# Recurrent layer with routed experts: rotated expert pipeline on the tensor engine, two-matmul router logits, filler matmuls in the transpose phase, and a new split and order of early work

A Trainium2 kernel in raw Bass, reviewed for correctness before it was run.

## The reference

~~~python
import numpy as np
import jax
import jax.numpy as jnp
def _softmax(x, axis=-1):
    return jax.nn.softmax(x, axis=axis)
def _gelu(x):
    return jax.nn.gelu(x, approximate=True)
def _silu(x):
    return jax.nn.silu(x)
def _sigmoid(x):
    return jax.nn.sigmoid(x)
def _layernorm(x, axis=-1, eps=1e-05):
    m = jnp.mean(x, axis=axis, keepdims=True)
    v = jnp.var(x, axis=axis, keepdims=True)
    return (x - m) / jnp.sqrt(v + eps)
def _scatter_add(tgt, idx, src, axis=0):
    return tgt.at[idx].add(src)
def _segment_sum(src, seg, n):
    return jax.ops.segment_sum(src, seg, n)
kernel_name = 'mk_recurrent_d1_jaxref_r8_36e326'
def setup_inputs(seed: int=0):
    np.random.seed(seed)
    _w = jnp.asarray
    def _L0_attn_setup():
        import jax, jax.numpy as jnp
        import numpy as np
        B, T, D_IN, D = (16, 256, 128, 128)
        LN_EPS = 1e-05
        def _lru_forward(x, W_in, b_in, params_log, W_mid, b_mid, w1_w, w1_b, w2_w, w2_b, ln_g, ln_b):
            u = jnp.einsum('btd,edh->ebth', x, W_in) + b_in[:, None, None, :]
            in_r, in_i, o = (u[0], u[1], u[2])
            p = jnp.exp(params_log)
            nu, theta, gamma = (p[0], p[1], p[2])
            lam = jnp.exp(jax.lax.complex(-nu, theta))
            uc = jax.lax.complex(gamma * in_r, gamma * in_i)
            f = jnp.broadcast_to(lam, uc.shape)
            def combine(a, b):
                fa, ua = a
                fb, ub = b
                return (fa * fb, fb * ua + ub)
            _, h = jax.lax.associative_scan(combine, (f, uc), axis=1)
            hidden = jnp.concatenate([h[:, -1, :].real, h[:, -1, :].imag], axis=-1)[None]
            hri = jnp.stack([h.real, h.imag])
            out2 = jnp.einsum('ebtd,edh->ebth', hri, W_mid) + b_mid[:, None, None, :]
            out = out2[0] - out2[1] + o
            y = jax.nn.gelu(out @ w1_w + w1_b, approximate=False)
            y = y @ w2_w + w2_b + out
            mean = jnp.mean(y, axis=-1, keepdims=True)
            var = jnp.var(y, axis=-1, keepdims=True)
            y = (y - mean) * jax.lax.rsqrt(var + LN_EPS) * ln_g + ln_b
            return (y, hidden)
        def _reference_tuple_inner(x, W_in, b_in, params_log, W_mid, b_mid, w1_w, w1_b, w2_w, w2_b, ln_g, ln_b):
            return _lru_forward(x, W_in, b_in, params_log, W_mid, b_mid, w1_w, w1_b, w2_w, w2_b, ln_g, ln_b)
        key = jax.random.key(seed)
        ks = jax.random.split(key, 13)
        s_in = 1.0 / np.sqrt(D_IN)
        s_d = 1.0 / np.sqrt(D)
        x = jax.random.normal(ks[0], (B, T, D_IN), jnp.float32)
        W_in = jax.random.uniform(ks[1], (3, D_IN, D), jnp.float32, -s_in, s_in)
        b_in = jax.random.uniform(ks[2], (3, D), jnp.float32, -s_in, s_in)
        r_min, r_max = (0.9, 0.999)
        u1 = jax.random.uniform(ks[3], (D,), jnp.float32)
        u2 = jax.random.uniform(ks[4], (D,), jnp.float32)
        nu_log = jnp.log(-0.5 * jnp.log(u1 * (r_max ** 2 - r_min ** 2) + r_min ** 2))
        theta_log = jnp.log(u2 * 2.0 * np.pi)
        lam_abs = jnp.exp(-jnp.exp(nu_log))
        gamma_log = jnp.log(jnp.sqrt(1.0 - lam_abs ** 2))
        params_log = jnp.stack([nu_log, theta_log, gamma_log])
        W_mid = jax.random.uniform(ks[5], (2, D, D), jnp.float32, -s_d, s_d)
        b_mid = jax.random.uniform(ks[6], (2, D), jnp.float32, -s_d, s_d)
        w1_w = jax.random.uniform(ks[7], (D, D), jnp.float32, -s_d, s_d)
        w1_b = jax.random.uniform(ks[8], (D,), jnp.float32, -s_d, s_d)
        w2_w = jax.random.uniform(ks[9], (D, D), jnp.float32, -s_d, s_d)
        w2_b = jax.random.uniform(ks[10], (D,), jnp.float32, -s_d, s_d)
        ln_g = jnp.ones((D,), jnp.float32)
        ln_b = jnp.zeros((D,), jnp.float32)
        return {'x': x, 'W_in': W_in, 'b_in': b_in, 'params_log': params_log, 'W_mid': W_mid, 'b_mid': b_mid, 'w1_w': w1_w, 'w1_b': w1_b, 'w2_w': w2_w, 'w2_b': w2_b, 'ln_g': ln_g, 'ln_b': ln_b}
    _L0_attn_in = _L0_attn_setup()
    def _L0_ffn_setup():
        import jax, jax.numpy as jnp
        import numpy as np
        D = 128
        H = 512
        E = 8
        B, N = (2, 256)
        key = jax.random.key(seed)
        ks = jax.random.split(key, 5)
        x = jax.random.normal(ks[0], (B, N, D), dtype=jnp.float32)
        W1 = jax.random.normal(ks[1], (E, D, H), dtype=jnp.float32) / np.sqrt(D)
        W2 = jax.random.normal(ks[2], (E, H, D), dtype=jnp.float32) / np.sqrt(H)
        Wg = jax.random.normal(ks[3], (D, E), dtype=jnp.float32) / np.sqrt(D)
        bg = jax.random.normal(ks[4], (E,), dtype=jnp.float32) * 0.01
        return {'x': x, 'W1': W1, 'W2': W2, 'Wg': Wg, 'bg': bg}
    _L0_ffn_in = _L0_ffn_setup()
    _d = {'L0_attn_x': _L0_attn_in['x'], 'L0_attn_W_in': _L0_attn_in['W_in'], 'L0_attn_b_in': _L0_attn_in['b_in'], 'L0_attn_params_log': _L0_attn_in['params_log'], 'L0_attn_W_mid': _L0_attn_in['W_mid'], 'L0_attn_b_mid': _L0_attn_in['b_mid'], 'L0_attn_w1_w': _L0_attn_in['w1_w'], 'L0_attn_w1_b': _L0_attn_in['w1_b'], 'L0_attn_w2_w': _L0_attn_in['w2_w'], 'L0_attn_w2_b': _L0_attn_in['w2_b'], 'L0_attn_ln_g': _L0_attn_in['ln_g'], 'L0_attn_ln_b': _L0_attn_in['ln_b'], 'L0_ffn_W1': _L0_ffn_in['W1'], 'L0_ffn_W2': _L0_ffn_in['W2'], 'L0_ffn_Wg': _L0_ffn_in['Wg'], 'L0_ffn_bg': _L0_ffn_in['bg']}
    _x0 = _d['L0_attn_x']
    _d['L0_attn_x'] = jax.random.normal(jax.random.fold_in(jax.random.key(seed), 1), (16, 256, 128), dtype=_x0.dtype)
    del _x0
    return _d
def reference(L0_attn_x, L0_attn_W_in, L0_attn_b_in, L0_attn_params_log, L0_attn_W_mid, L0_attn_b_mid, L0_attn_w1_w, L0_attn_w1_b, L0_attn_w2_w, L0_attn_w2_b, L0_attn_ln_g, L0_attn_ln_b, L0_ffn_W1, L0_ffn_W2, L0_ffn_Wg, L0_ffn_bg):
    def _L0_attn_ref(x, W_in, b_in, params_log, W_mid, b_mid, w1_w, w1_b, w2_w, w2_b, ln_g, ln_b):
        import jax, jax.numpy as jnp
        import numpy as np
        B, T, D_IN, D = (16, 256, 128, 128)
        LN_EPS = 1e-05
        def _lru_forward(x, W_in, b_in, params_log, W_mid, b_mid, w1_w, w1_b, w2_w, w2_b, ln_g, ln_b):
            u = jnp.einsum('btd,edh->ebth', x, W_in) + b_in[:, None, None, :]
            in_r, in_i, o = (u[0], u[1], u[2])
            p = jnp.exp(params_log)
            nu, theta, gamma = (p[0], p[1], p[2])
            lam = jnp.exp(jax.lax.complex(-nu, theta))
            uc = jax.lax.complex(gamma * in_r, gamma * in_i)
            f = jnp.broadcast_to(lam, uc.shape)
            def combine(a, b):
                fa, ua = a
                fb, ub = b
                return (fa * fb, fb * ua + ub)
            _, h = jax.lax.associative_scan(combine, (f, uc), axis=1)
            hidden = jnp.concatenate([h[:, -1, :].real, h[:, -1, :].imag], axis=-1)[None]
            hri = jnp.stack([h.real, h.imag])
            out2 = jnp.einsum('ebtd,edh->ebth', hri, W_mid) + b_mid[:, None, None, :]
            out = out2[0] - out2[1] + o
            y = jax.nn.gelu(out @ w1_w + w1_b, approximate=False)
            y = y @ w2_w + w2_b + out
            mean = jnp.mean(y, axis=-1, keepdims=True)
            var = jnp.var(y, axis=-1, keepdims=True)
            y = (y - mean) * jax.lax.rsqrt(var + LN_EPS) * ln_g + ln_b
            return (y, hidden)
        def _reference_tuple_inner(x, W_in, b_in, params_log, W_mid, b_mid, w1_w, w1_b, w2_w, w2_b, ln_g, ln_b):
            return _lru_forward(x, W_in, b_in, params_log, W_mid, b_mid, w1_w, w1_b, w2_w, w2_b, ln_g, ln_b)
        return _reference_tuple_inner(x, W_in, b_in, params_log, W_mid, b_mid, w1_w, w1_b, w2_w, w2_b, ln_g, ln_b)[0]
    def _L0_ffn_ref(x, W1, W2, Wg, bg):
        import jax, jax.numpy as jnp
        import numpy as np
        D = 128
        H = 512
        E = 8
        B, N = (2, 256)
        b, n, d = x.shape
        e = Wg.shape[1]
        xf = x.reshape(b * n, d)
        logits = xf @ Wg + bg
        one_hot = jax.nn.one_hot(jnp.argmax(logits, axis=-1), e, dtype=x.dtype)
        h = jax.nn.gelu(jnp.einsum('td,edh->eth', xf, W1), approximate=True)
        y = jnp.einsum('eth,ehd->etd', h, W2)
        out = jnp.einsum('etd,te->td', y, one_hot)
        return out.reshape(b, n, d)
    x = L0_attn_x
    xn = _layernorm(x, axis=-1)
    s = _L0_attn_ref(xn, L0_attn_W_in, L0_attn_b_in, L0_attn_params_log, L0_attn_W_mid, L0_attn_b_mid, L0_attn_w1_w, L0_attn_w1_b, L0_attn_w2_w, L0_attn_w2_b, L0_attn_ln_g, L0_attn_ln_b)
    g = _silu(_L0_ffn_ref(xn, L0_ffn_W1, L0_ffn_W2, L0_ffn_Wg, L0_ffn_bg))
    x = x + s * g
    return x
_drawn_inputs = setup_inputs
def setup_inputs(seed=0):
    import zlib
    import numpy as np
    out = dict(_drawn_inputs(seed))
    spreads = {'L0_attn_ln_g': (1.0, 0.2), 'L0_attn_ln_b': (0.0, 0.1)}
    factors = {'L0_attn_w1_b': 6.279}
    for name, (base, spread) in spreads.items():
        noise = np.random.default_rng([zlib.crc32(name.encode()), seed]).standard_normal(out[name].shape)
        drawn = base * np.exp(spread * noise) if base else spread * noise
        out[name] = jnp.asarray(drawn.astype(out[name].dtype))
    for name, factor in factors.items():
        out[name] = (out[name] * factor).astype(out[name].dtype)
    return out
~~~

## The kernel before

This version passed the check below.

Parts that the change does not touch are left out, as marked.

~~~python
from contextlib import ExitStack
import concourse.bass as bass
from concourse import mybir
P = 128
F32 = mybir.dt.float32
F32R = mybir.dt.float32r
BF16 = mybir.dt.bfloat16
I32 = mybir.dt.int32
ALU = mybir.AluOpType
ACT = mybir.ActivationFunctionType
AX_X = mybir.AxisListType.X
CH = 4
EPS = 1e-5
TWO_PI = 6.283185307179586
TWO_PI_HI = 6.28125
TWO_PI_LO = TWO_PI - TWO_PI_HI
def lru_moe(nc, x, W_small, columns, rows, W1, W2, Wg, bg, out):
    B, T, D = x.shape
    _, E, H = W1.shape
    NB = B * T // (P * CH)
    NT = NB * CH
    K = T // CH
    HALF = NB // 2
    BPH = B // 2
    COLS = BPH * K
    HC = H // P
    NTILE = NT + E - 1
    NTOK = B * T
    RW = D + 4
    RING = 4
    NBLK = 2 * CH
    HEAD = 10
    ROUNDS = (NTILE - 1 - HEAD) // RING
    WCH = H
    NWCH = E * H // WCH
    UP_DMA = 4
    ACT_J = CH // 2
    XB = 4
    PAIRS = NB // 2
    assert D == P and K * 2 == P and H == 512 and E == 8 and NB == 8 and HEAD % RING == 2
    xs_dram = nc.dram_tensor("sorted_rows", (NTILE * P, RW), F32, kind="Internal").ap()
    gate_dram = nc.dram_tensor("gate_rows", (NTOK + RING * P, D), F32, kind="Internal").ap()
    ctx = ExitStack()
    with ctx:
        def sb(name, shape, dt=F32):
            return ctx.enter_context(nc.sbuf_tensor(name, shape, dt))
        def sem(name):
            return ctx.enter_context(nc.semaphore(name))
        bank = [ctx.enter_context(nc.psum_tensor(f"bank{i}", [P, 512], F32)) for i in range(8)]
        x_sb = sb("x_sb", [P, NB, CH, D])
        xn = sb("xn", [P, NT, RW])
        x_h = sb("x_h", [P, CH, NB * P], F32R)
        x_l = sb("x_l", [P, CH, NB * P], F32R)
        w_small = sb("w_small", [P, 7, D])
        wi, wm, w1s, w2s = w_small[:, 0:3, :], w_small[:, 3:5, :], w_small[:, 5, :], w_small[:, 6, :]
        wg = sb("wg", [P, E])
        wg_h = sb("wg_h", [P, E], F32R)
        wg_l = sb("wg_l", [P, E], F32R)
        up_h = sb("up_h", [P, E * H], F32R)
        up_l = sb("up_l", [P, E * H], F32R)
        down_w = sb("down_w", [P, E * H])
        cols_sb = sb("cols_sb", [P, 10])
        plog, bin_c, bmid_c = cols_sb[:, 0:3], cols_sb[:, 3:6], cols_sb[:, 6:8]
        w1b_c, w2b_c = cols_sb[:, 8:9], cols_sb[:, 9:10]
        g_row = sb("g_row", [P, D])
        b_row = sb("b_row", [P, D])
        bg_row = sb("bg_row", [P, E])
        ident = sb("ident", [P, P])
        tri = sb("tri", [P, P], BF16)
        ones_b = sb("ones_b", [P, P], BF16)
        neg_half = sb("neg_half", [P, HALF])
        eps_c = sb("eps_c", [P, 1])
        e_minus = sb("e_minus", [P, E])
        tile_at = sb("tile_at", [P, NTILE])
        pexp = sb("pexp", [P, 3])
        mag = sb("mag", [P, 2])
# ... lines 77 to 140 left out
        wtmp = part(1536, 2, CH + 1, D)
        lg = part(2816, NT, E)
        posm = part(2816, E, NT)
        cand = part(3072, NT, E)
# ... lines 145 to 260 left out
        def _(sp):
            for bb in range(NB):
                sp.dma_start(x_sb[:, bb, :, :], x_dram[bb]).then_inc(x_in[bb], 16)
                if bb == 1:
                    sp.dma_start(wg[:, :], Wg).then_inc(win_in, 16)
            sp.dma_start(w_small[:, 3:7, :], W_small[:, 3:7, :]).then_inc(wmid_in, 16)
            sp.dma_start(bg_row[:, :], bg.rearrange("(a d) -> a d", a=1).broadcast_to([P, E])).then_inc(row_in, 16)
            sp.dma_start(g_row[:, :], rows[0:1, :].broadcast_to([P, D])).then_inc(row_in, 16)
            sp.dma_start(b_row[:, :], rows[1:2, :].broadcast_to([P, D])).then_inc(row_in, 16)
            sp.wait_ge(fill_ready, 1)
            rounds = NTILE // RING
            whole = rounds * RING * P
            for u in range(RING):
                sp.dma_start(xs_dram[0:whole, :].rearrange("(i u p) c -> u p i c", u=RING, p=P)[u],
                             fill[:, u, :].unsqueeze(1).broadcast_to([P, rounds, RW])).then_inc(filled, 16)
            sp.dma_start(xs_dram[whole:NTILE * P, :].rearrange("(u p) c -> p u c", p=P),
                         fill[:, 0:NTILE - rounds * RING, :]).then_inc(filled, 16)
# ... lines 278 to 307 left out
        def _(pool):
            G = nc.gpsimd
# ... lines 310 to 346 left out
            def extend(powers, tmp, n):
                shape = list(powers[:, 1:3, ..., 0:n + 1].shape)
                re = powers[:, 1:2, ..., n:n + 1].broadcast_to(shape)
                im = powers[:, 2:3, ..., n:n + 1].broadcast_to(shape)
                a, b = tmp
                mark(G.tensor_tensor(a, powers[:, 1:3, ..., 0:n + 1], re, ALU.mult))
                link(G.tensor_tensor(b, powers[:, 0:2, ..., 0:n + 1], im, ALU.mult))
                link(G.tensor_tensor(powers[:, 1:3, ..., n:2 * n + 1], a, b, ALU.add))
                link(G.tensor_scalar(powers[:, 0, ..., n:2 * n + 1], powers[:, 2, ..., n:2 * n + 1], -1.0, None,
                                     ALU.mult))
            def extend_pw(n):
                extend(pw, [pwt[:, i, :, 0:2 * (n + 1)].rearrange("p a (c l) -> p a c l", c=2) for i in range(2)], n)
            pool.wait_ge(cs_ready, 1)
            link(G.tensor_scalar(pw[:, 1:3, 1, 1], pw[:, 1:3, 0, 1], mag[:, 0:1], None, ALU.mult))
            link(G.tensor_scalar(pw[:, 0, :, 1], pw[:, 2, :, 1], -1.0, None, ALU.mult))
            extend_pw(1)
            normalise(0)
            extend_pw(2)
            normalise(1)
            G.tensor_scalar(glam[:, :, :], pw[:, :, 1, :], pexp[:, 2:3], None, ALU.mult).then_inc(lam_ready, 1)
            for bb in range(2, NB):
                normalise(bb)
            link(G.tensor_tensor(vsum[:, :, 0:2], pw[:, :, 1, 0:2], pw[:, :, 1, 2:4], ALU.add))
            link(G.tensor_tensor(vsum[:, :, 2], vsum[:, :, 0], vsum[:, :, 1], ALU.add))
            mark(G.tensor_scalar(vsum[:, 1:3, 0], vsum[:, 1:3, 2], bin_c[:, 0:1], None, ALU.mult))
            link(G.tensor_scalar(vsum[:, 0:2, 1], vsum[:, 0:2, 2], bin_c[:, 1:2], None, ALU.mult))
            mark(G.tensor_tensor(vbias[:, 0:2], vsum[:, 1:3, 0], vsum[:, 0:2, 1], ALU.add))
            link(G.tensor_copy(tab[:, :, 1], pw[:, :, 0, CH]))
# ... lines 375 to 385 left out
            for n in range(NT):
                G.indirect_dma_start(out=xs_dram, out_offset=bass.IndirectOffsetOnAxis(ap=slot[:, n:n + 1], axis=0),
                                     in_=xn[:, n, :], in_offset=None).then_inc(sorted_out, 16)
            def inverse_std(b, done):
                n = slice(b * HALF, (b + 1) * HALF)
                mark(G.tensor_scalar(fveps[:, n], fmv[:, n, 1], EPS, None, ALU.add))
                link(G.tensor_scalar(fnmean[:, n], fmv[:, n, 0], -1.0, None, ALU.mult))
                link(G.tensor_tensor(frstd[:, n], fveps[:, n], neg_half[:], ALU.pow))
                G.tensor_tensor(fnmr[:, n], fnmean[:, n], frstd[:, n], ALU.mult).then_inc(done, 1)
# ... lines 395 to 400 left out
            def affine(j, row, op):
                pool.wait_ge(pool_step, count[0])
                mark(G.tensor_tensor(s_blk(j), s_blk(j),
                                     row[:].unsqueeze(1).broadcast_to([P, HALF, D]), op))
            pool.wait_ge(row_ready, 2)
            for t in range(NTILE):
                pool.wait_ge(gate_ready, t + 1)
                G.indirect_dma_start(out=gate_dram, out_offset=bass.IndirectOffsetOnAxis(ap=token[:, t:t + 1], axis=0),
                                     in_=gate[:, t % RING, :], in_offset=None).then_inc(gate_out[t % RING], 16)
                if t < CH:
                    pool.wait_ge(fstat_ready, t + 1)
# ... lines 412 to 423 left out
                G.tensor_tensor(x_sb[:, bb, :, :], x_sb[:, bb, :, :], s_sb[:, bb, :, :],
                                ALU.add).then_inc(half0_ready, 1)
            pool.wait_ge(pool_step, count[0])
            for k in range(CH, NBLK):
                combine(k - CH)
                pool.wait_ge(fstat_ready, k + 1)
                inverse_std(k, frstd_ready)
        @block.scalar
        def _(act):
            S = nc.scalar
            act.dma_start(cols_sb[:, :], columns).then_inc(par_in, 16)
            act.dma_start(w_small[:, 0:3, :], W_small[:, 0:3, :]).then_inc(win_in, 16)
            act.wait_ge(par_in, 16)
            S.activation(pexp[:], plog, ACT.Exp).then_inc(act_step, 1)
            act.wait_ge(act_step, 1)
            S.activation(mag[:, 0:1], pexp[:, 0:1], ACT.Exp, scale=-1.0)
            S.activation(mag[:, 1:2], pexp[:, 0:1], ACT.Exp, scale=-float(CH)).then_inc(exp_ready, 1)
            act.wait_ge(win_in, 32)
            S.copy(wg_h[:], wg[:]).then_inc(wgH_ready, 1)
            act.wait_ge(wT_done, 1)
            S.copy(wT[:, :, :], ps_wT[:, 0:2 * D]).then_inc(wT_ready, 1)
            act.wait_ge(ang_ready, 1)
            S.activation(pw[:, 1:3, 0, 1], ang[:, 4:6], ACT.Sin).then_inc(cs_ready, 1)
            def deviation(pair):
                act.wait_ge(stat_ready, 2 * pair + 2)
                n = slice(2 * pair * CH, 2 * (pair + 1) * CH)
                S.activation(std[:, n], mv[:, n, 1], ACT.Sqrt, bias=eps_c[:, 0:1]).then_inc(std_ready, 1)
            def normalise(bb):
                act.wait_ge(rstd_ready, bb // 2 + 1)
                for j in range(ACT_J):
                    n = bb * CH + j
                    last = S.activation(xn[:, n, 0:D], x_sb[:, bb, j, :], ACT.Identity,
                                        bias=nmr[:, n:n + 1], scale=rstd[:, n:n + 1])
                last.then_inc(xn_ready, 1)
            def upper_x(bb):
                act.wait_ge(xT_done, bb + 1)
                S.copy(x_h[:, :, bb * P:(bb + 1) * P],
                       ps_x[bb % XB][:, :].rearrange("p (j c) -> p j c", j=CH)).then_inc(xH_ready, 1)
            act.wait_ge(eps_ready, 1)
# ... lines 463 to 470 left out
            act.wait_ge(lam_ready, 1)
            S.mul(decay[:], pw[:, 1, 1, 0:1].broadcast_to([P, COLS]), mag[:, 1:2]).then_inc(decay_ready, 1)
            act.wait_ge(row_in, 16 * 3)
            S.mul(g_row[:], g_row[:], 0.5).then_inc(row_ready, 1)
            S.mul(b_row[:], b_row[:], 0.5).then_inc(row_ready, 1)
            act.wait_ge(vT_done, 1)
            S.copy(v_h[:, 0, :, :], wi[:, 0:2, :])
            S.copy(v_h[:, 1:3, :, :], ps_vT[0][:, :])
            S.copy(v_h[:, 3, :, :], ps_vT[1][:, 0:2 * D]).then_inc(vH_ready, 1)
            act.wait_ge(wmid_in, 16)
            for l in range(CH + 1):
# ... lines 482 to 484 left out
            for c in range(NWCH):
                cols = slice(c * WCH, (c + 1) * WCH)
                act.wait_ge(up_in[c * UP_DMA // NWCH], 16)
                S.copy(up_h[:, cols], up_l[:, cols].bitcast(F32)).then_inc(wH_ready, 1)
            act.wait_ge(m0_ready, 1)
            S.copy(m_h[:, 0, :], m_0)
            S.copy(m_h[:, 1:CH, :], ps_m[:, D:CH * D]).then_inc(mH_ready, 1)
            def block_step(b, first, last):
                if b <= last:
# ... lines 494 to 506 left out
                if first <= k <= last:
                    act.wait_ge(yT_done, k + 1)
                    S.copy(s_blk(k), q3(ps_y[k % 2][:, :])).then_inc(ytok_ready, 1)
            for b in range(CH + 3):
                block_step(b, 0, CH - 1)
            def step(t, s):
                if s + 1 < NTILE:
                    act.wait_ge(xsT_done, t + 2)
                    S.copy(xs_h[:, (s + 1) % 2, :], ps_xs[(s + 1) % 2][:, 0:P]).then_inc(xsH_ready, 1)
                if s < NTILE:
                    act.wait_ge(up_done, t + 1)
# ... lines 518 to 520 left out
                if 0 <= s - 1 < NTILE:
                    act.wait_ge(hT_done, t)
                    if s >= 3:
                        act.wait_ge(down_done, t - 2)
                    S.copy(ht[:, (s - 1) % 2, :], ps_hT[(s - 1) % 2][:, :]).then_inc(ht_ready, 1)
                if s >= 2:
                    act.wait_ge(down_done, t - 1)
                    S.activation(th[:, s % 2, :], ps_dn[s % 2][:, 0:D], ACT.Tanh, scale=0.5).then_inc(th_ready, 1)
            act.wait_ge(xsT_done, 1)
            S.copy(xs_h[:, 0, :], ps_xs[0][:, 0:P]).then_inc(xsH_ready, 1)
            for t in range(HEAD):
                step(t, t)
            with act.Fori(0, ROUNDS) as i:
                for u in range(RING):
                    step(i * RING + HEAD + u, HEAD + u)
            for t in range(HEAD + ROUNDS * RING, NTILE + 2):
                step(t, t)
            for b in range(CH, NBLK + 3):
                block_step(b, CH, NBLK - 1)
        @block.vector
        def _(dve):
            V = nc.vector
# ... lines 543 to 548 left out
            def link(ins):
                mark(ins)
                settle()
            def lower(dst, whole, upper):
                return V.tensor_tensor(dst, whole, upper.bitcast(F32), ALU.subtract)
            def stats(bb):
                dve.wait_ge(x_in[bb], 16)
# ... lines 556 to 561 left out
            def lower_x(bb):
                dve.wait_ge(xH_ready, bb + 1)
                lower(x_l[:, :, bb * P:(bb + 1) * P], ps_x[bb % XB][:, :].rearrange("p (j c) -> p j c", j=CH),
                      x_h[:, :, bb * P:(bb + 1) * P]).then_inc(xL_ready, 1)
            def inverse_std(pair):
                dve.wait_ge(std_ready, pair + 1)
# ... lines 568 to 570 left out
                                       op0=ALU.mult, op1=ALU.mult).then_inc(rstd_ready, 1)
            stats(0)
            stats(1)
            dve.wait_ge(exp_ready, 1)
            link(V.tensor_scalar(angi[:], pexp[:, 1:2], 1.0 / TWO_PI, None, ALU.mult))
            link(V.tensor_copy(ang[:, 0:1], angi[:]))
            link(V.scalar_tensor_tensor(out=ang[:, 1:2], in0=ang[:, 0:1], scalar=-TWO_PI_HI, in1=pexp[:, 1:2],
                                        op0=ALU.mult, op1=ALU.add))
            link(V.scalar_tensor_tensor(out=ang[:, 2:3], in0=ang[:, 0:1], scalar=-TWO_PI_LO, in1=ang[:, 1:2],
                                        op0=ALU.mult, op1=ALU.add))
            link(V.tensor_scalar(ang[:, 5:6], ang[:, 2:3], 3.1415925, -3.1415925, ALU.min, ALU.max))
            link(V.scalar_tensor_tensor(out=ang[:, 3:4], in0=ang[:, 5:6], scalar=-1.0, in1=ang[:, 5:6],
                                        op0=ALU.mult, op1=ALU.max))
            V.tensor_scalar(ang[:, 4:5], ang[:, 3:4], -1.0, TWO_PI / 4, ALU.mult, ALU.add).then_inc(ang_ready, 1)
            stats(2)
            inverse_std(0)
            stats(3)
            dve.wait_ge(wgH_ready, 1)
            lower(wg_l[:], wg[:], wg_h[:]).then_inc(wgL_ready, 1)
            stats(4)
            inverse_std(1)
            stats(5)
            lower_x(0)
            stats(6)
            lower_x(1)
            inverse_std(2)
            stats(7)
            lower_x(2)
            inverse_std(3)
            dve.wait_ge(lam_ready, 1)
            dve.wait_ge(wT_ready, 1)
            for l in range(1, CH):
                V.tensor_scalar(tvp[:, l - 1, 0, :], wT[:, 1, :], pw[:, 2, 1, l:l + 1], None, ALU.mult)
                mark(V.tensor_scalar(tvp[:, l - 1, 1, :], wT[:, 1, :], pw[:, 1, 1, l:l + 1], None, ALU.mult))
            lower_x(3)
            lower_x(4)
            settle()
            for l in range(1, CH):
                V.scalar_tensor_tensor(out=tv[:, l - 1, 0, :], in0=wT[:, 0, :], scalar=pw[:, 1, 1, l:l + 1],
                                       in1=tvp[:, l - 1, 0, :], op0=ALU.mult, op1=ALU.subtract)
                last = V.scalar_tensor_tensor(out=tv[:, l - 1, 1, :], in0=wT[:, 0, :], scalar=pw[:, 2, 1, l:l + 1],
                                              in1=tvp[:, l - 1, 1, :], op0=ALU.mult, op1=ALU.add)
            last.then_inc(tv_ready, 1)
            lower_x(5)
            lower_x(6)
            lower_x(7)
            dve.wait_ge(logits_done, 1)
            dve.wait_ge(row_in, 16 * 3)
            dve.wait_ge(const_ready, 1)
            link(V.tensor_tensor(lg, ps_lg[:, 0:NT * E].rearrange("p (n e) -> p n e", e=E),
                                 bg_row[:].unsqueeze(1).broadcast_to([P, NT, E]), ALU.add))
            link(V.tensor_reduce(top[:], lg, AX_X, ALU.max))
            link(V.tensor_tensor(cand, lg, top[:].unsqueeze(2).broadcast_to([P, NT, E]), ALU.is_equal))
            link(V.tensor_tensor(cand, cand, e_minus[:].unsqueeze(1).broadcast_to([P, NT, E]), ALU.mult))
            link(V.tensor_reduce(pick[:], cand, AX_X, ALU.min))
            V.tensor_tensor(onehot, pick[:].unsqueeze(1).broadcast_to([P, E, NT]),
                            e_minus[:].unsqueeze(2).broadcast_to([P, E, NT]), ALU.is_equal).then_inc(onehot_ready, 1)
            dve.wait_ge(vH_ready, 1)
            lower(v_l[:, 0, :, :], wi[:, 0:2, :], v_h[:, 0, :, :])
            lower(v_l[:, 1:3, :, :], ps_vT[0][:, :], v_h[:, 1:3, :, :])
            lower(v_l[:, 3, :, :], ps_vT[1][:, 0:2 * D], v_h[:, 3, :, :]).then_inc(vL_ready, 1)
            dve.wait_ge(count_done, 1)
            before = ps_rt[:, 0:E * NT].rearrange("p (e n) -> p e n", e=E)
            link(V.tensor_copy(aug[:, :, 1:NT + 1], ps_rt[:, E * NT:2 * E * NT].rearrange("p (e n) -> p e n", e=E)))
            link(V.tensor_reduce(cnt[:], aug[:, :, 1:NT + 1], AX_X, ALU.add))
            link(V.tensor_scalar(cnti[:], cnt[:], float(P - 1), None, ALU.add))
            link(V.tensor_scalar(cnti[:], cnti[:], 7, 7, ALU.logical_shift_right, ALU.logical_shift_left))
            mark(V.memset(aug[:, 0, 0:1], 0.0))
            link(V.tensor_tensor(aug[:, 1:E, 0], cnti[:, 0:E - 1], cnt[:, 0:E - 1], ALU.subtract))
# ... lines 640 to 644 left out
            V.tensor_copy(slot[:], slot_f[:]).then_inc(slot_ready, 1)
            link(V.tensor_tensor(tcmp, tile_at[:].unsqueeze(2).broadcast_to([P, NTILE, E - 1]),
                                 base[:, 1:E, 0].unsqueeze(1).broadcast_to([P, NTILE, E - 1]), ALU.is_ge))
            link(V.tensor_reduce(tex_f[:], tcmp, AX_X, ALU.add))
            V.tensor_scalar(tex[:], tex_f[:], float(H), None, ALU.mult).then_inc(tex_ready, 1)
            dve.wait_ge(wtmp_ready, 1)
            for l in range(CH + 1):
# ... lines 652 to 656 left out
            def rotate(hf):
# ... lines 658 to 660 left out
                if hf:
                    dve.wait_ge(carry_ready, 2 * hf)
                for dst, src, b, tb in ((ra, vr, br, cosk), (rb, vi, bi, sink), (rc, vi, bi, cosk), (rd, vr, br, sink)):
                    last = V.scalar_tensor_tensor(out=bk(dst), in0=bk(src[:]), scalar=b, in1=over_b(tb),
                                                  op0=ALU.add, op1=ALU.mult)
                last.then_inc(rot_ready, 1)
            def scan(hf):
                dve.wait_ge(rot_ready, hf + 1)
                mark(V.tensor_tensor(ra, ra, rb, ALU.add))
                link(V.tensor_tensor(rc, rc, rd, ALU.subtract))
                mark(V.tensor_tensor_scan(rb, decay[:], ra, 0.0, ALU.mult, ALU.add))
                link(V.tensor_tensor_scan(rd, decay[:], rc, 0.0, ALU.mult, ALU.add))
            def rotate_back(hf, c):
                tab_r, tab_i, op = ((cosk, sink, ALU.subtract), (sink, cosk, ALU.add))[c]
                mark(V.tensor_tensor(bk(ra), bk(rb), over_b(tab_r), ALU.mult))
                link(V.tensor_tensor(bk(rc), bk(rd), over_b(tab_i), ALU.mult))
                last = V.tensor_tensor(bk(carry[:, c, hf * COLS:(hf + 1) * COLS])[:, :, 1:K], bk(ra)[:, :, 0:K - 1],
                                       bk(rc)[:, :, 0:K - 1], op)
                last.then_inc(carry_ready, 1)
                dve.wait_ge(carry_ready, 2 * hf + c + 1)
            dve.wait_ge(table_ready, 1)
            rotate(0)
            dve.wait_ge(m_done, 1)
            V.tensor_tensor(m_0, ps_m[:, 0:D], wi[:, 2, :], ALU.add).then_inc(m0_ready, 1)
            scan(0)
            rotate_back(0, 0)
            rotate_back(0, 1)
            dve.wait_ge(mH_ready, 1)
            dve.wait_ge(m0_ready, 1)
            lower(m_l[:, 0, :], m_0, m_h[:, 0, :])
            lower(m_l[:, 1:CH, :], ps_m[:, D:CH * D], m_h[:, 1:CH, :])
            V.tensor_tensor_scan(obias[:], pw[:, 1, 1, 0:1].broadcast_to([P, CH]), ps_mb[:, 0:CH], bm[:, 0:1],
                                 ALU.mult, ALU.add).then_inc(mL_ready, 1)
            def lower_w(c):
                cols = slice(c * WCH, (c + 1) * WCH)
                dve.wait_ge(wH_ready, c + 1)
                lower(up_l[:, cols], up_l[:, cols].bitcast(F32), up_h[:, cols]).then_inc(wL_ready, 1)
            def block_step(b, first, last):
                k = b - 2
                if first <= k <= last:
                    dve.wait_ge(w2_done, k + 1)
                    if k >= 2:
                        dve.wait_ge(yT_done, k - 1)
                    V.scalar_tensor_tensor(out=yT[:, k % 2, :], in0=ps_2[k % 2][:, :], scalar=w2b_c[:, 0:1],
                                           in1=outT[:, k % 4, :], op0=ALU.add, op1=ALU.add).then_inc(y_ready, 1)
                k = b - 3
                if first <= k <= last:
                    dve.wait_ge(ytok_ready, k + 1)
                    for q in range(HALF):
                        mark(V.bn_stats(fst[:, k * HALF + q, :], s_blk(k)[:, q, :]))
                    settle()
                    for q in range(HALF):
# ... lines 713 to 717 left out
            for b in range(2, CH + 3):
# ... lines 719 to 721 left out
                elif b == 3:
                    rotate_back(1, 0)
                    lower_w(2)
                elif b == 4:
                    rotate_back(1, 1)
                    lower_w(3)
                elif b == 5:
                    for c in range(4, NWCH):
                        lower_w(c)
            def lower_xs(t, s):
                dve.wait_ge(xsH_ready, t + 1)
                V.tensor_copy(token[:, bass.ds(t, 1)], xs_in[:, s % RING, D:D + 1].bitcast(I32))
                lower(xs_l[:, s % 2, :], ps_xs[s % 2][:, 0:P], xs_h[:, s % 2, :]).then_inc(xsL_ready, 1)
            def silu2(t, s, rnd):
                dve.wait_ge(th_ready, t + 1)
                if s >= RING:
                    dve.wait_ge(gate_out[s % RING], rnd * 16)
                V.scalar_tensor_tensor(out=gate[:, s % RING, :], in0=th[:, s % 2, :], scalar=1.0,
                                       in1=ps_dn[s % 2][:, 0:D], op0=ALU.add, op1=ALU.mult).then_inc(gate_ready, 1)
            def step(t, s, rnd):
                if s + 1 < NTILE:
                    lower_xs(t + 1, s + 1)
                if s >= 2:
                    silu2(t - 2, s - 2, rnd)
            lower_xs(0, 0)
            for t in range(HEAD):
                step(t, t, (t - 2) // RING)
            with dve.Fori(0, ROUNDS) as i:
                for u in range(RING):
                    step(i * RING + HEAD + u, HEAD + u, i + (HEAD + u - 2) // RING)
            for t in range(HEAD + ROUNDS * RING, NTILE + 2):
                step(t, t, (t - 2) // RING)
            def finish(k):
                j = k - CH
# ... lines 756 to 775 left out
                if b - 4 >= CH:
                    finish(b - 4)
        @block.tensor
        def _(pe):
            mm, tr = nc.tensor.matmul, nc.tensor.transpose
            def mm3(dst, a_h, a_l, b_h, b_l, start, stop):
                mm(dst, a_h, b_h, start=start, stop=False)
                mm(dst, a_h, b_l, start=False, stop=False)
                return mm(dst, a_l, b_h, start=False, stop=stop)
            pe.wait_ge(const_ready, 1)
            pe.wait_ge(win_in, 16 * 2)
            tr(ps_wT[:, 0:D], wi[:, 0, :], ident[:])
            tr(ps_wT[:, D:2 * D], wi[:, 1, :], ident[:]).then_inc(wT_done, 1)
            def logits(bb):
                pe.wait_ge(xL_ready, bb + 1)
                for j in range(CH):
                    n = bb * CH + j
                    tok = slice(bb * P, (bb + 1) * P)
                    last = mm3(ps_lg[:, n * E:(n + 1) * E], x_h[:, j, tok], x_l[:, j, tok], wg_h[:], wg_l[:],
                               start=True, stop=True)
                return last
            pe.wait_ge(wgL_ready, 1)
            for bb in range(NB):
                pe.wait_ge(xn_ready, bb + 1)
                pe.wait_ge(xnp_ready, bb + 1)
                if bb >= XB:
                    pe.wait_ge(xL_ready, bb - XB + 1)
                for j in range(CH):
                    last = tr(ps_x[bb % XB][:, j * P:(j + 1) * P], xn[:, bb * CH + j, 0:D], ident[:])
                last.then_inc(xT_done, 1)
                if bb >= 3:
                    logits(bb - 3)
            logits(NB - 3)
            pe.wait_ge(tv_ready, 1)
            for i in range(2 * (CH - 1)):
                l, c = divmod(i, 2)
                last = tr(ps_vT[i // 4][:, (i % 4) * D:(i % 4 + 1) * D], tv[:, l, c, :], ident[:])
            last.then_inc(vT_done, 1)
            logits(NB - 2)
            logits(NB - 1).then_inc(logits_done, 1)
            pe.wait_ge(onehot_ready, 1)
            hot = onehot.rearrange("p e n -> p (e n)")
            mm(ps_rt[:, 0:E * NT], tri[:], hot, start=True, stop=True)
            mm(ps_rt[:, E * NT:2 * E * NT], ones_b[:], hot, start=True, stop=True).then_inc(count_done, 1)
            pe.wait_ge(vL_ready, 1)
            def chunk_sums(hf):
                cols = slice(hf * COLS, (hf + 1) * COLS)
                for c in range(2):
                    for i in range(CH):
                        l = CH - 1 - i
                        last = mm3(ps_v[hf][c][:, :], v_h[:, l, c, :], v_l[:, l, c, :], x_h[:, i, cols], x_l[:, i, cols],
                                   start=(i == 0), stop=(i == CH - 1))
                last.then_inc(vin_done, 1)
            chunk_sums(0)
            pe.wait_ge(bc_ready, 1)
            mm(ps_m[:, :], wT[:, 0, :], b_w[:, 0:CH, :].rearrange("p l d -> p (l d)"), start=True, stop=False)
            mm(ps_m[:, :], wT[:, 1, :], c_w[:, 0:CH, :].rearrange("p l d -> p (l d)"), start=False, stop=True)
            for l in range(CH):
                mm(ps_mb[:, l:l + 1], b_w[:, l, :], bin_c[:, 0:1], start=True, stop=False)
                last = mm(ps_mb[:, l:l + 1], c_w[:, l, :], bin_c[:, 1:2], start=False, stop=True)
            last.then_inc(m_done, 1)
            chunk_sums(1)
            pe.wait_ge(mL_ready, 1)
            def block_step(b, first, last):
                if b <= last:
# ... lines 841 to 845 left out
                    for i in range(j + 1):
                        mm3(o, m_h[:, j - i, :], m_l[:, j - i, :], x_h[:, i, cols], x_l[:, i, cols],
                            start=(i == 0), stop=False)
                    pe.wait_ge(carry_ready, 2 * hf + 2)
                    mm(o, b_w[:, j + 1, :], carry[:, 0, cols], start=False, stop=False)
                    mm(o, c_w[:, j + 1, :], carry[:, 1, cols], start=False, stop=True).then_inc(o_done, 1)
                k = b - 1
                if first <= k <= last:
                    pe.wait_ge(outT_ready, k + 1)
                    mm(ps_1[k % 2][:, :], w1s, outT[:, k % 4, :], start=True, stop=True).then_inc(w1_done, 1)
                k = b - 2
                if first <= k <= last:
# ... lines 858 to 860 left out
                    if k >= 2:
                        pe.wait_ge(y_ready, k - 1)
                    mm(ps_2[k % 2][:, :], w2s, g1[:, k % 2, :], start=True, stop=True).then_inc(w2_done, 1)
                k = b - 3
                if first <= k <= last:
# ... lines 866 to 876 left out
            pe.wait_ge(ytok_ready, CH)
            def transpose_x(t, s, rnd):
                r = s % RING
                pe.wait_ge(xs_ld[r], rnd * 16 + 16)
                tr(ps_xs[s % 2][:, 0:P], xs_in[:, r, 0:D], ident[:]).then_inc(xsT_done, 1)
            def experts(t, n):
                return nc.values_load_multi_w_load_instructions(
                    tex[0:1, bass.ds(t, n)], engines=[mybir.EngineType.PE], min_val=0, max_val=(E - 1) * H)[1]
            def up(t, s, e):
                dst, a_h, a_l = ps_up[s % 2][:, :], xs_h[:, s % 2, :], xs_l[:, s % 2, :]
                pe.wait_ge(xsL_ready, t + 1)
                mm3(dst, a_h, a_l, up_h[:, bass.ds(e, H)], up_l[:, bass.ds(e, H)],
                    start=True, stop=True).then_inc(up_done, 1)
            def transpose_h(t, s):
                pe.wait_ge(hid_ready, t + 1)
                for c in range(HC):
                    last = tr(ps_hT[s % 2][:, c * P:(c + 1) * P], hid[:, s % 2, c * P:(c + 1) * P], ident[:])
                last.then_inc(hT_done, 1)
            def down(t, s, e):
                dst = ps_dn[s % 2][:, 0:D]
                pe.wait_ge(ht_ready, t + 1)
                if s >= 2:
                    pe.wait_ge(gate_ready, t - 1)
                for c in range(HC):
                    last = mm(dst, ht[:, s % 2, c * P:(c + 1) * P], down_w[:, bass.ds(e + c * D, D)],
                              start=(c == 0), stop=(c == HC - 1))
                last.then_inc(down_done, 1)
            def step(t, s, rnd, e_up, e_down):
                if s + 1 < NTILE:
                    transpose_x(t + 1, s + 1, rnd)
                if s < NTILE:
                    up(t, s, e_up)
                if 0 <= s - 1 < NTILE:
                    transpose_h(t - 1, s - 1)
                if s >= 2:
                    down(t - 2, s - 2, e_down)
            def steps(t0, s0, n, rnd_of):
                lo = min(2, s0)
                e = experts(t0 - lo, min(n, NTILE - s0) + lo)
                for u in range(n):
                    step(t0 + u, s0 + u, rnd_of(u), e[u + lo] if s0 + u < NTILE else None,
                         e[u + lo - 2] if s0 + u >= 2 else None)
            transpose_x(0, 0, 0)
            steps(0, 0, 2, lambda u: (u + 1) // RING)
            for t in range(2, HEAD, RING):
                steps(t, t, RING, lambda u: (t + u + 1) // RING)
            with pe.Fori(0, ROUNDS) as i:
                steps(i * RING + HEAD, HEAD, RING, lambda u: i + (HEAD + u + 1) // RING)
            t = HEAD + ROUNDS * RING
            steps(t, t, NTILE + 2 - t, lambda u: (t + u + 1) // RING)
            pe.wait_ge(hid_ready, NTILE)
            pe.wait_ge(gate_ready, NTILE)
            for b in range(CH, NBLK + 3):
                block_step(b, CH, NBLK - 1)
def kernel(L0_attn_x, L0_attn_W_in, L0_attn_b_in, L0_attn_params_log, L0_attn_W_mid, L0_attn_b_mid,
           L0_attn_w1_w, L0_attn_w1_b, L0_attn_w2_w, L0_attn_w2_b, L0_attn_ln_g, L0_attn_ln_b,
           L0_ffn_W1, L0_ffn_W2, L0_ffn_Wg, L0_ffn_bg):
    import numpy as np
    import concourse.bacc as bacc
    from concourse.bass_utils import run_bass_kernel_spmd
    E, H, D = L0_ffn_W2.shape
    laid_out = {
        "x": L0_attn_x,
        "w_small": np.concatenate([L0_attn_W_in, L0_attn_W_mid, L0_attn_w1_w[None], L0_attn_w2_w[None]]
                                  ).transpose(1, 0, 2),
        "columns": np.concatenate([L0_attn_params_log, L0_attn_b_in, L0_attn_b_mid, L0_attn_w1_b[None],
                                   L0_attn_w2_b[None]]).transpose(1, 0),
        "rows": np.stack([L0_attn_ln_g, L0_attn_ln_b]),
        "w1": np.asarray(L0_ffn_W1).transpose(1, 0, 2),
        "w2": np.asarray(L0_ffn_W2).reshape(E, H // P, P, D).transpose(2, 0, 1, 3),
        "wg": L0_ffn_Wg,
        "bg": L0_ffn_bg,
    }
    nc = bacc.Bacc("TRN2", target_bir_lowering=False, num_devices=1)
    arrays, args = {}, []
    for name, value in laid_out.items():
        a = np.ascontiguousarray(value)
        arrays[f"{name}_dram"] = a
        args.append(nc.dram_tensor(f"{name}_dram", a.shape, mybir.dt.from_np(a.dtype), kind="ExternalInput").ap())
    out = nc.dram_tensor("out_dram", L0_attn_x.shape, F32, kind="ExternalOutput").ap()
# ... lines 957 to 960 left out
~~~

## The change

The change aims to keep the tensor engine denser and shorten the critical path. Router logits take two matmuls per token tile instead of three: the high and low halves of `Wg` sit side by side in `wg_hl`, and the vector engine sums the two result halves. Filler matmuls keep the array busy while it waits for normalised rows, and the scalar engine takes three of every four row blocks of the normalisation. The expert loop is rotated so that each trip starts with a `down` whose inputs are already waiting, and the `m_l` and `obias` work is moved ahead of the second `rotate_back`.

~~~diff
--- before.py
+++ after.py
@@ -29,13 +29,14 @@
     RW = D + 4
     RING = 4
     NBLK = 2 * CH
     HEAD = 10
-    ROUNDS = (NTILE - 1 - HEAD) // RING
+    ROUNDS = (NTILE - 2 - HEAD) // RING
     WCH = H
     NWCH = E * H // WCH
     UP_DMA = 4
-    ACT_J = CH // 2
+    ACT_J = CH - 1
+    WARM = 8
     XB = 4
     PAIRS = NB // 2
     assert D == P and K * 2 == P and H == 512 and E == 8 and NB == 8 and HEAD % RING == 2
     xs_dram = nc.dram_tensor("sorted_rows", (NTILE * P, RW), F32, kind="Internal").ap()
@@ -53,10 +54,10 @@
         x_l = sb("x_l", [P, CH, NB * P], F32R)
         w_small = sb("w_small", [P, 7, D])
         wi, wm, w1s, w2s = w_small[:, 0:3, :], w_small[:, 3:5, :], w_small[:, 5, :], w_small[:, 6, :]
         wg = sb("wg", [P, E])
-        wg_h = sb("wg_h", [P, E], F32R)
-        wg_l = sb("wg_l", [P, E], F32R)
+        wg_hl = sb("wg_hl", [P, 2 * E], F32R)
+        wg_h, wg_l = wg_hl[:, 0:E], wg_hl[:, E:2 * E]
         up_h = sb("up_h", [P, E * H], F32R)
         up_l = sb("up_l", [P, E * H], F32R)
         down_w = sb("down_w", [P, E * H])
         cols_sb = sb("cols_sb", [P, 10])
@@ -438,9 +439,9 @@
             act.wait_ge(act_step, 1)
             S.activation(mag[:, 0:1], pexp[:, 0:1], ACT.Exp, scale=-1.0)
             S.activation(mag[:, 1:2], pexp[:, 0:1], ACT.Exp, scale=-float(CH)).then_inc(exp_ready, 1)
             act.wait_ge(win_in, 32)
-            S.copy(wg_h[:], wg[:]).then_inc(wgH_ready, 1)
+            S.copy(wg_h, wg[:]).then_inc(wgH_ready, 1)
             act.wait_ge(wT_done, 1)
             S.copy(wT[:, :, :], ps_wT[:, 0:2 * D]).then_inc(wT_ready, 1)
             act.wait_ge(ang_ready, 1)
             S.activation(pw[:, 1:3, 0, 1], ang[:, 4:6], ACT.Sin).then_inc(cs_ready, 1)
@@ -585,9 +586,9 @@
             stats(2)
             inverse_std(0)
             stats(3)
             dve.wait_ge(wgH_ready, 1)
-            lower(wg_l[:], wg[:], wg_h[:]).then_inc(wgL_ready, 1)
+            lower(wg_l, wg[:], wg_h).then_inc(wgL_ready, 1)
             stats(4)
             inverse_std(1)
             stats(5)
             lower_x(0)
@@ -616,10 +617,11 @@
             lower_x(7)
             dve.wait_ge(logits_done, 1)
             dve.wait_ge(row_in, 16 * 3)
             dve.wait_ge(const_ready, 1)
-            link(V.tensor_tensor(lg, ps_lg[:, 0:NT * E].rearrange("p (n e) -> p n e", e=E),
-                                 bg_row[:].unsqueeze(1).broadcast_to([P, NT, E]), ALU.add))
+            parts = ps_lg[:, :].rearrange("p (n a e) -> p n a e", a=2, e=E)
+            link(V.tensor_tensor(lg, parts[:, :, 0, :], bg_row[:].unsqueeze(1).broadcast_to([P, NT, E]), ALU.add))
+            link(V.tensor_tensor(lg, lg, parts[:, :, 1, :], ALU.add))
             link(V.tensor_reduce(top[:], lg, AX_X, ALU.max))
             link(V.tensor_tensor(cand, lg, top[:].unsqueeze(2).broadcast_to([P, NT, E]), ALU.is_equal))
             link(V.tensor_tensor(cand, cand, e_minus[:].unsqueeze(1).broadcast_to([P, NT, E]), ALU.mult))
             link(V.tensor_reduce(pick[:], cand, AX_X, ALU.min))
@@ -683,15 +685,15 @@
             dve.wait_ge(m_done, 1)
             V.tensor_tensor(m_0, ps_m[:, 0:D], wi[:, 2, :], ALU.add).then_inc(m0_ready, 1)
             scan(0)
             rotate_back(0, 0)
-            rotate_back(0, 1)
             dve.wait_ge(mH_ready, 1)
             dve.wait_ge(m0_ready, 1)
             lower(m_l[:, 0, :], m_0, m_h[:, 0, :])
             lower(m_l[:, 1:CH, :], ps_m[:, D:CH * D], m_h[:, 1:CH, :])
             V.tensor_tensor_scan(obias[:], pw[:, 1, 1, 0:1].broadcast_to([P, CH]), ps_mb[:, 0:CH], bm[:, 0:1],
                                  ALU.mult, ALU.add).then_inc(mL_ready, 1)
+            rotate_back(0, 1)
             def lower_w(c):
                 cols = slice(c * WCH, (c + 1) * WCH)
                 dve.wait_ge(wH_ready, c + 1)
                 lower(up_l[:, cols], up_l[:, cols].bitcast(F32), up_h[:, cols]).then_inc(wL_ready, 1)
@@ -790,13 +792,18 @@
                 pe.wait_ge(xL_ready, bb + 1)
                 for j in range(CH):
                     n = bb * CH + j
                     tok = slice(bb * P, (bb + 1) * P)
-                    last = mm3(ps_lg[:, n * E:(n + 1) * E], x_h[:, j, tok], x_l[:, j, tok], wg_h[:], wg_l[:],
-                               start=True, stop=True)
+                    dst = ps_lg[:, 2 * n * E:2 * (n + 1) * E]
+                    mm(dst, x_h[:, j, tok], wg_hl[:, :], start=True, stop=False)
+                    last = mm(dst[:, 0:E], x_l[:, j, tok], wg_h, start=False, stop=True)
                 return last
+            def busy(n):
+                for _ in range(n):
+                    mm(ps_rt[:, 0:P], ones_b[:], ones_b[:], start=True, stop=True)
             pe.wait_ge(wgL_ready, 1)
             for bb in range(NB):
+                busy(WARM)
                 pe.wait_ge(xn_ready, bb + 1)
                 pe.wait_ge(xnp_ready, bb + 1)
                 if bb >= XB:
                     pe.wait_ge(xL_ready, bb - XB + 1)
@@ -900,31 +907,32 @@
                 for c in range(HC):
                     last = mm(dst, ht[:, s % 2, c * P:(c + 1) * P], down_w[:, bass.ds(e + c * D, D)],
                               start=(c == 0), stop=(c == HC - 1))
                 last.then_inc(down_done, 1)
-            def step(t, s, rnd, e_up, e_down):
+            def first_part(t, s, rnd, e):
                 if s + 1 < NTILE:
                     transpose_x(t + 1, s + 1, rnd)
                 if s < NTILE:
-                    up(t, s, e_up)
+                    up(t, s, e)
                 if 0 <= s - 1 < NTILE:
                     transpose_h(t - 1, s - 1)
-                if s >= 2:
-                    down(t - 2, s - 2, e_down)
             def steps(t0, s0, n, rnd_of):
                 lo = min(2, s0)
-                e = experts(t0 - lo, min(n, NTILE - s0) + lo)
+                e = experts(t0 - lo, min(n + 1, NTILE - s0) + lo)
                 for u in range(n):
-                    step(t0 + u, s0 + u, rnd_of(u), e[u + lo] if s0 + u < NTILE else None,
-                         e[u + lo - 2] if s0 + u >= 2 else None)
+                    s = s0 + u
+                    if s >= 2:
+                        down(t0 + u - 2, s - 2, e[u + lo - 2])
+                    first_part(t0 + u + 1, s + 1, rnd_of(u), e[u + 1 + lo] if s + 1 < NTILE else None)
             transpose_x(0, 0, 0)
-            steps(0, 0, 2, lambda u: (u + 1) // RING)
+            first_part(0, 0, 0, experts(0, 1)[0])
+            steps(0, 0, 2, lambda u: (u + 2) // RING)
             for t in range(2, HEAD, RING):
-                steps(t, t, RING, lambda u: (t + u + 1) // RING)
+                steps(t, t, RING, lambda u: (t + u + 2) // RING)
             with pe.Fori(0, ROUNDS) as i:
-                steps(i * RING + HEAD, HEAD, RING, lambda u: i + (HEAD + u + 1) // RING)
+                steps(i * RING + HEAD, HEAD, RING, lambda u: i + (HEAD + u + 2) // RING)
             t = HEAD + ROUNDS * RING
-            steps(t, t, NTILE + 2 - t, lambda u: (t + u + 1) // RING)
+            steps(t, t, NTILE + 2 - t, lambda u: (t + u + 2) // RING)
             pe.wait_ge(hid_ready, NTILE)
             pe.wait_ge(gate_ready, NTILE)
             for b in range(CH, NBLK + 3):
                 block_step(b, CH, NBLK - 1)
~~~

## The check

The check is the build for the chip, then a run in the instruction-level simulator with its race detector on. The run must end, and the outputs must be finite and agree with the reference within bounds. The ways it can end:

A. it passes
B. a data race: two accesses to the same memory (SBUF, PSUM or DRAM) that nothing orders, a PSUM bank conflict among them
C. a semaphore race: a wait that different increments can meet, or an increment or clear that is not ordered with a wait and can change what the wait sees
D. deadlock or hang: instructions wait on each other for ever, whether the build finds the cycle, the simulator stops, or the run times out
E. NaN or inf turns up in an output or on the way
F. wrong values: finite, but they differ from the reference by more than the check allows
G. a read of memory that was never written or still holds another tile's data, or an access out of bounds
H. the build refuses the kernel: no space, an operand or instruction that the hardware rules do not allow, or a check of the builder such as low-precision accumulation
I. the chip stops the program with an error

## The review, before the run

**Expert pipeline order.** The old PE stream is tx0, tx1, up0, tx2, up1, th0, tx3, up2, th1, down0, tx4 and so on. The new prologue `first_part(0, 0, 0, ...)`, followed by `down(t-2)` and `first_part(t+1)`, unrolls to the same stream. Every PE wait therefore keeps its place against ACT and DVE, and reuse of `ps_xs`, `ps_up`, `ps_hT` and `ps_dn` is unchanged.

**Counts.** NTILE is 39 and HEAD is 10, so ROUNDS becomes 27 // 4 = 6 and the tail covers t = 34..40.
- The last loop trip reaches t = 33, which transposes tile 35. Seven rounds would have asked for tile 39.
- `transpose_x` serves tile t+2, and its round is `(t + u + 2) // RING`. In the loop this is `i + (HEAD + u + 2) // RING`, which is correct.
- The visible ACT and DVE loops use the same ROUNDS, with tails up to NTILE + 2.

**Expert registers.** In the loop `experts(i*4+8, 7)` gives `e[u]` for `down` of tile i*4+8+u and `e[u+3]` for `up` of tile i*4+11+u. Both match.
- The tail loads tiles 32..38. Its largest indices are `e[6]` for `down(38)` and `e[6]` for `up(38)`.
- `steps(0, 0, 2)` loads three values and uses indices 1 and 2.
- At most seven values are live in a group, where six were before. This is a small register risk.

**Logits.** `dst` is 16 columns and 32 tiles fill exactly 512, one bank. The first matmul starts the group. The second adds to columns 0:8, whose bits the first has just set.
- The Trainium skill's PSUM page says a starting matmul clears bits over the whole bank but leaves the data. Each group finishes before the next starts, so earlier sums survive.
- Columns 8:16 never receive a matmul with `stop=True`. The same page says that flag has no observable effect in hardware. A strict group check in the tool, kept per column, would object.
- The DVE adds each take one PSUM input, and `link` orders the in-place second add. Only the summation order changes, at a size far below likely router gaps.
- `wg_h` and `wg_l` are now access patterns, and every visible use drops the `[:]`.

**Filler matmuls.** `busy` writes `ps_rt[:, 0:P]` much earlier than before. The bank assignment is not shown, so this place deserves the least trust.
- Sharing a bank with `ps_x` or `ps_lg` would break it. Four `ps_x` banks, one `ps_lg`, two `ps_vT` and one for `ps_wT` and `ps_rt` make eight, so a clean layout exists.
- If `ps_rt` shares with `ps_wT`, the ACT read is still ordered. The `wT` copy precedes `deviation(0)` on ACT, DVE `inverse_std(0)` waits for `std_ready`, and `wgL_ready` follows that. PE waits for `wgL_ready` before the first filler.
- `ones_b` must be complete by `const_ready`. DVE relies on the same semaphore for `e_minus`, which suggests that it closes the whole block of constants.
- The later real `ps_rt` matmuls start their own groups, so filler data does not survive.

**Moved `rotate_back(0, 1)`.** `mH_ready` depends on `m0_ready` and ACT work, not on `carry_ready`, so no cycle appears. The carry counts remain 1 then 2, and PE still waits for 2. `m_l` and `obias` already had to live through the second half's rotation buffers, so no new overlap arises. The wait at the end of `rotate_back(0, 0)` protects `ra` and `rc`.

**ACT_J = 3.** ACT writes j = 0..2 and Pool should write j = 3. PE waits for both `xn_ready` and `xnp_ready`; `xn_ready` is incremented once per block on the ACT side that is visible. Pool's `normalise` is hidden. It would break only if it assumed an even split.

Chances: A 0.77, B 0.07, C 0.01, D 0.02, E 0.01, F 0.03, G 0.03, H 0.05, I 0.01.

Forecast: A

## The result

The version passed the check.

## Which parts matter

Each of these was run through the same check:

- the change without its part at lines 33 to 33 (from `ROUNDS = (NTILE - 1 - HEAD) // RING`) of the kernel before: deadlocked ("DeadlockException: Deadlock detected! / simulate(): machine quiescent with 7 timeline(s) still parked — deadlock: /   core 0 I-1433: parked on SemWait { wait: SyncWait { sync_type: semaphore, id: 186, ant_name: Some("th_ready"), wait_mode: sem_ge_imm, wait_value: Some(37), wait_reg: None }, receive_overhead_ns: 11 }")
- the change without its part at lines 442 to 589 (from `S.copy(wg_h[:], wg[:]).then_inc(wgH_ready, 1)`) of the kernel before: passed the check
- the change without its part at lines 694 to 799 (from `def lower_w(c):`) of the kernel before: read memory that it had not written, or went out of bounds ("RuntimeError: Attempt to read data for psum tensor bank2 (id: 3) accessed memory that's partially uninitialized")

## Why

The version passed the check, which was run with the race detector on. Two of the runs with a part left out show places where the change had to be made as a whole.

**Loop count.** The rotation leaves the PE waits, transposes and matmuls of the expert pipeline in their old order; it changes the register loads and moves the loop boundary. A trip now begins with `down` of tile t-2 and then calls `first_part` for t+1, so its transpose reaches tile t+2, where it used to reach t+1.

- NT is 32 and NTILE is 39. The new ROUNDS is 27 // 4 = 6, so the last trip ends at t = 33 and transposes tile 35.
- The old formula gives 28 // 4 = 7. The last trip (i = 6, u = 3) then has t = 37 and asks for tile 39, one past the last.
- The guard `if s + 1 < NTILE:` does not help. Inside the loop `s` is the build-time `HEAD + u + 1`, at most 14.

The run with the old ROUNDS deadlocked with a wait on `th_ready` for 37. The code fits that value.

- The PE holder comes first in code order. In the last loop trip, after `down` of tile 35, it reaches `pe.wait_ge(xs_ld[r], rnd * 16 + 16)` with r = 3 and rnd = 9, so it wants 160. Tiles 3, 7, ..., 35 give that slot nine loads, or 144, at one load of 16 per tile. The loader is left out above, so that rate is inferred.
- `up` of tile 38 stands after that wait, and `down` of tile 36 stands later, in the tail.
- ACT, in its tail step t = 38, needs `up_done` at 39 before it reaches the Tanh of tile 36.
- DVE, also in its tail step t = 38, waits in `silu2` for `th_ready` 36 + 1 = 37.

So DVE waits for ACT, ACT for PE, and PE for a load that never comes. The message shown names only the `th_ready` wait; the rest comes from the code.

**Logits layout.** Each token tile now fills 16 columns through `dst = ps_lg[:, 2 * n * E:2 * (n + 1) * E]`, so 32 tiles fill all 512. DVE reads the same layout through `parts`.

With the part from `def lower_w(c):` left out, `mm3` writes only columns 0 to 255 while DVE still reads 16 per tile. That run stopped on a partly uninitialised `bank2`. The binding of banks is left out above, but this is the changed PSUM read that loses its writer, so `bank2` is very probably `ps_lg`.

Columns 8:16 of each tile get `start=True, stop=False`, and the matmul with `stop=True` writes only columns 0:8. The passing run shows that the check accepts this.

**Filler matmuls.** `busy` writes `ps_rt[:, 0:P]` only inside the loop over `bb`. The routing matmul over columns 0:256 comes later on the same engine with `start=True`, so it replaces those values. DVE reads `ps_rt` after `count_done`. A filler placed after the routing matmul and before DVE's read would overwrite columns 0:128 of what DVE reads as `before` (not run).

**Moved `rotate_back(0, 1)`.** The last part left out also contains its new position, while its removal from the old place stays. Had that run gone further, `carry_ready` would have stopped at 1, while PE's `pe.wait_ge(carry_ready, 2 * hf + 2)` asks for at least 2, as does the wait in `rotate(1)` (not run as a separate case). In the whole version the two increments still come in order, and `mH_ready` needs `m0_ready`, not `carry_ready`.

**Without effect on the result.** Keeping `wg_h[:]` and `wg_l[:]` in the copy and in `lower` passed, so that part only changes spelling.

**Not settled.** No run isolates the filler, `ACT_J = CH - 1` or the new place of `rotate_back(0, 1)`. Pool's `normalise` and the sharing of banks are left out above. The whole version's pass covers them only together.

## On a chip

The pass says nothing about whether the filler matmuls keep the tensor engine at its higher clock: the Trainium skill's page on TensorE describes a free-running activity window of about 3.4 µs, and nothing shown measures these eight small matmuls per block against it. The same holds for the speed of the rotated loop. No run on a chip is shown.

## The review in hindsight

The forecast was right. The deciding step was the count in "The last loop trip reaches t = 33, which transposes tile 35. Seven rounds would have asked for tile 39." The run with seven rounds deadlocked, and its wait value of 37 fits that count.

The second useful step was "`dst` is 16 columns and 32 tiles fill exactly 512, one bank." The run that kept the new reader with the old writer failed on unwritten PSUM.

The review worried that "A strict group check in the tool, kept per column, would object" to columns 8:16. The passing run closes that for this check.

One thing was left unsaid. The count was right, but the review did not say that the guard `if s + 1 < NTILE:` is fixed at build time inside the loop, which is why a trip too many hangs where it might have been expected to skip the missing tile.

It also noted that "every visible use drops the `[:]`" without asking whether that was needed. The run that kept `[:]` passed.

Its least trusted place, the filler in `ps_rt`, held in the passing version, though no run tests it alone.

## What to carry to other kernels

When a software pipeline is rotated, recompute the loop count from the furthest look-ahead of the last trip, and check whether the guards in the body see the runtime index or a build-time stand-in. Here, with the old count, one trip too many asks for a tile that does not exist, and the message shown names a wait on another semaphore. When the column layout of a PSUM bank changes, change writer and reader together and count the columns each one covers.
